# A change to a kernel

A Trainium2 kernel in raw Bass. Each change is traced through the code before it is run; then its result is given, and at the end why.

## The inputs

The reference program's inputs, by name, type and shape:

~~~text
x: float32 [12500, 128]
src: int32 [412500]
dst: int32 [412500]
edge_attr_64: float32 [412500, 64]
edge_weight: float32 [412500]
L0_gnn_W_msg_w: float32 [128, 192]
L0_gnn_W_msg_b: float32 [128]
L0_gnn_W_msg2_w: float32 [128, 128]
L0_gnn_W_msg2_b: float32 [128]
L0_gnn_W_apply_w: float32 [128, 256]
L0_gnn_W_apply_b: float32 [128]
L1_gnn_W_self: float32 [128, 128]
L1_gnn_b_self: float32 [128]
L1_gnn_W_nb: float32 [128, 128]
L1_gnn_b_nb: float32 [128]
L1_gnn_gamma: float32 [128]
L1_gnn_beta: float32 [128]
~~~

## The kernel

This version passes the check below. Parts that the changes do not touch are left out, as marked.

~~~python
import concourse.bass as bass
from concourse import mybir
from contextlib import ExitStack
F32 = mybir.dt.float32
BF16 = mybir.dt.bfloat16
I32 = mybir.dt.int32
ALU = mybir.AluOpType
ACT = mybir.ActivationFunctionType
AX = mybir.AxisListType
ds = bass.ds
P = 128
N = 12500
E = 412500
DE = 64
G = 4
T = -(-E // (P * G)) * G
EP = T * P
NG = T // G
NBODY = NG // 8
NPOOL = -(-NG // 8)
NBATCH = -(-(N + P) // (P * G))
NT = NBATCH * G
LAST = NT - G
NLAST = (N - LAST * P) // G
NP = NT * P
LEN = EP // P
PARTS = 8
BIG = 3.4028234e38
LN_EPS = 1e-5
NORM_EPS = 1e-9
# ... lines 31 to 37 stand in the diff
    self_rows = nc.dram_tensor("self_rows", (NP, P), F32, kind="Internal").ap()
    coef_flat = [nc.dram_tensor(n, (EP,), F32, kind="Internal").ap() for n in ("inv_flat", "alpha_flat")]
    with ExitStack() as ctx:
        def sb(name, shape, dt=F32):
            return ctx.enter_context(nc.sbuf_tensor(name, shape, dt))
        def sem(name):
            return ctx.enter_context(nc.semaphore(name))
# ... lines 45 to 58 stand in the diff
        ones_b = sb("ones_b", [P, P], BF16)
        bias3 = sb("bias3", [P, 4, P], BF16)
        onec = sb("onec", [P, 1])
        zeroc = sb("zeroc", [P, 1])
        eps = sb("eps", [P, 1])
        stat6 = sb("stat6", [P, NT, 6])
        mean = sb("mean", [P, NT])
        var = sb("var", [P, NT])
        sc_a = sb("sc_a", [P, NT])
# ... lines 68 to 73 stand in the diff
        def bias_rows(n):
            return bias3[:, bias_at[n]:bias_at[n] + 1, :].to_broadcast([P, G, P])
        def over4(n):
            return brow[:, BS.index(n):BS.index(n) + 1, :].to_broadcast([P, G, P])
# ... lines 78 to 86 left out
        def batch(c):
            return ds(c * (G * P), G * P)
        def q_rows(c):
            return xq[:, ds(c * G, G), :]
        def q_tile(c, t):
            return flat(xq[:, ds(c * G + t, 1), :])
        def u_tile(c, t):
            return acc[:, ds(c * (G * P) + t * P, P)]
        def of_tile(arr, c, t):
            return arr[:, ds(c * G + t, 1)]
        def scan_arrays(room):
            halo = room[:, 0:LEN + 2].bitcast(I32)
            eq = room[:, 3 * LEN + 2:3 * LEN + 2 + (LEN + 2) // 2].bitcast(BF16)[:, 0:LEN + 1]
            return halo, room[:, 0:LEN], room[:, LEN + 2:2 * LEN + 2], room[:, 2 * LEN + 2:3 * LEN + 2], eq
        cnt_arrays = scan_arrays(acc)
        soft_arrays = scan_arrays(flat(xq[:, :, :]))
# ... lines 103 to 109 stand in the diff
        ht_in, sums_in, h2_out = place[4], place[2:4], place[6:10]
        h2_in, h2t, self_out = place[8:10], place[0:2], place[4:6]
        squares, self_in, fin = place[6:8] + place[2:4], place[4:6] + place[8:10], place[0:2]
        banks = [ctx.enter_context(nc.psum_tensor(f"bank{i}", [P, G * P], F32)) for i in range(8)]
        ps_z, ps_m1t, ps_m2, ps_agg = banks[0:2], banks[2:4], banks[4:6], banks[6:8]
        ps_nb = banks[2:6]
        names = """weights_loaded counts_in_loaded soft_in_loaded tile_arrays_loaded pad_zeroed constants_made
            vector_order pool_order pool_turns vector_turns
            bias_ready var0_ready root0_ready normed0_ready normed0_turned ht0_ready p_in_psum p_ready
# ... lines 119 to 137 stand in the diff
        def each(eng, count, body):
            body(0)
            with eng.Fori(1, count) as c:
                body(c)
        def rounds(eng, body, slots, lag=0):
            for c in range(slots):
                body(c, c, 0)
            with eng.Fori(1, NBATCH // slots) as i:
                for h in range(slots):
                    body(slots * i + h, h, i)
            for c in range(NBATCH // slots * slots, NBATCH + lag):
# ... lines 149 to 151 left out
        def used(slots, h):
            return (NBATCH - 1 - h) // slots + 1
        def has(c, lag=0):
            return not isinstance(c, int) or 0 <= c - lag < NBATCH
        def before(c, h, i):
            return c - 1, 1 - h, (i if h else i - 1)
        def bodies(eng, body, between=(), beside=None):
            between = dict(between)
            body(0)
            at = 1
            for stop in [*sorted(between), PRE]:
                if stop > at:
                    with eng.Fori(at, stop) as i:
                        body(i)
                at = stop
# ... lines 167 to 170 left out
            with eng.Fori(PRE + 1, PRE + NBATCH - 1) as i:
                beside(i)
            beside(PRE + NBATCH - 1)
            with eng.Fori(PRE + NBATCH, NBODY) as i:
                body(i)
            for i in range(NBODY, NPOOL + 1):
                body(i)
        def live(i, k, lag):
            return not isinstance(i, int) or 0 <= 8 * i + k - lag < NG
        class Order:
            def __init__(self, eng, s):
                self.eng, self.s, self.start, self.n = eng, s, 0, 0
            def link(self, ins):
                self.n += 1
                ins.then_inc(self.s, 1)
                self.eng.wait_ge(self.s, self.start + self.n)
            def rounds(self, body, slots):
# ... lines 188 to 193 left out
                self.start, self.n = start + NBATCH, 0
        CHUNKS1 = [range(0, 6), range(6, 12), range(12, 18), range(18, 23), range(23, NBATCH)]
        def columns(arr, chunk):
            return arr[:, chunk[0] * G:(chunk[-1] + 1) * G]
# ... lines 198 to 202 left out
        def _(sp):
# ... lines 204 to 207 left out
            def table_rows(table, c):
                return table[ds(c * (G * P), G * P), :].rearrange("(p t) f -> p t f", t=G)
            def last_rows(table):
                return table[LAST * P:N, :].rearrange("(p t) f -> p t f", t=G)
            sp.dma_start(cnt_arrays[0], dst_halo).then_inc(S["counts_in_loaded"], 16)
            sp.dma_start(by_batch(0, parts[1]), tiled(x, 0, parts[1])).then_inc(s_x[0], 16)
            sp.dma_start(brow[:, :, :].rearrange("p k f -> p (k f)"), rows.partition_broadcast(P)).then_inc(S["weights_loaded"], 16)
            for n in range(1, 4):
                sp.dma_start(by_batch(parts[n], parts[n + 1]), tiled(x, parts[n], parts[n + 1])).then_inc(s_x[n], 16)
# ... lines 217 to 226 stand in the diff
                    sp.dma_start(ht_rows[ds(c * P, P), :], ht0[h]).then_inc(S2["ht_stored"][h], 16)
                if has(c, 1):
                    c, h, i = before(c, h, i)
                    sp.wait_ge(S["p_ready"], c + 1)
                    sp.dma_start(table_rows(p_table, c), four(p_out[h])).then_inc(S2["p_stored"][h], 16)
# ... lines 232 to 234 left out
                tot = (cnt_arrays, soft_arrays)[n][3]
                sp.dma_start(coef_flat[n].rearrange("(p l) -> p l", p=P), tot).then_inc(S["scalars_stored"], 16)
            def stage_scalars(n):
                whole = T // P
# ... lines 239 to 248 stand in the diff
                if later(c):
                    sp.wait_ge(S["pre_added"], c)
                sp.dma_start(ht_in, ht_rows[ds(c * P, P), :]).then_inc(S["ht_loaded"], 16)
                if not isinstance(c, int) or c < NBATCH - 1:
                    sp.dma_start(xq[:, ds(c * G, G), :], table_rows(x, c)).then_inc(S["x_reloaded"], 16)
                else:
                    sp.dma_start(xq[0:NLAST, LAST:NT, :], last_rows(x)).then_inc(S["x_reloaded"], 16)
            def edges0(i, beside=None):
# ... lines 257 to 279 stand in the diff
            at = 1
            def reuse_x():
                sp.wait_ge(S["pad_zeroed"], 2)
                stage_scalars(1)
                loads0(PRE)
            for stop, what in ((2, load_soft), (at_step[-1] + 1, lambda: store_scalars(1)), (PRE, reuse_x)):
                with sp.Fori(at, stop) as i:
                    loads0(i)
                at = stop
                what()
            with sp.Fori(PRE + 1, PRE + NBATCH - 1) as i:
                edges0(i, i - PRE)
            loads0(PRE + NBATCH - 1)
# ... lines 293 to 301 stand in the diff
            rounds(sp, store_h2, 4)
            for h in range(4):
                sp.wait_ge(S2["h2_stored"][h], 16 * used(4, h))
            def beside1(c, h, i):
                if has(c):
                    if later(c, 2):
                        sp.wait_ge(S["h2_turned"], c - 1)
                    sp.dma_start(four(h2_in[h]), table_rows(h_table, c)).then_inc(S2["h2_loaded"][h], 16)
                if has(c, 2):
                    sp.wait_ge(S["self_ready"], c - 1)
# ... lines 312 to 322 stand in the diff
                if later(c, 4):
                    sp.wait_ge(S["u_ready"], c - 3)
                sp.dma_start(four(self_in[h]), table_rows(self_rows, c)).then_inc(S2["self_loaded"][h], 16)
            rounds(sp, load_self, 4)
            def store_out(c, h, i):
                sp.wait_ge(S["fin_ready"], c + 1)
                if isinstance(c, int) and c == NBATCH - 1:
                    sp.dma_start(last_rows(out), four(fin[h])[0:NLAST, :, :]).then_inc(S2["out_stored"][h], 16)
                else:
                    sp.dma_start(table_rows(out, c), four(fin[h])).then_inc(S2["out_stored"][h], 16)
            pairs(sp, store_out)
            for h in range(2):
                sp.wait_ge(S2["out_stored"][h], 16 * used(2, h))
        @block.gpsimd
        def _(pool):
            pool.memset(xq[:, LAST:NT, :], 0.0).then_inc(S["pad_zeroed"], 1)
            pool.memset(ident[:, :], 0.0).then_inc(S["pool_order"], 1)
            pool.iota(iota[:, :], [[1, P]], base=0, channel_multiplier=0,
                      allow_small_or_imprecise_dtypes=True).then_inc(S["constants_made"], 1)
            pool.memset(ones_b[:, :], 1.0).then_inc(S["constants_made"], 1)
# ... lines 343 to 355 stand in the diff
                        if k == 0 or later(i):
                            pool.sem_inc(S["pool_turns"], 1)
                        if not live(i, 4 * h + k, 0):
                            break
                        for j in range(G):
                            pool.indirect_dma_start(
                                out=rows_ring[:, 16 * h + G * k + j, :], out_offset=None, in_=table[:, :],
                                in_offset=bass.IndirectOffsetOnAxis(ap=idx[:, h, G * k + j:G * k + j + 1], axis=0),
                            ).then_inc(s_rows[layer][4 * h + k], 16)
            pool.wait_ge(S["bias_ready"], 1)
            for h in range(2):
                pool.wait_ge(S2["p_stored"][h], 16 * used(2, h))
                pool.wait_ge(S2["ht_stored"][h], 16 * used(2, h))
            each(pool, NBODY, lambda i: gather(0, p_table, i))
            gather(0, p_table, NBODY)
            with pool.Fori(0, NBATCH) as c:
                pool.wait_ge(S["x1_in_psum"], c + 1)
                pool.sem_inc(S["pool_turns"], 1)
                pool.tensor_copy(acc[:, batch(c)], zeroc[:, :].to_broadcast([P, G * P])).then_inc(S["sums_zeroed1"], 1)
            for h in range(4):
                pool.wait_ge(S2["h2_stored"][h], 16 * used(4, h))
            each(pool, NBODY, lambda i: gather(1, h_table, i))
            gather(1, h_table, NBODY)
            with pool.Fori(0, NBATCH) as c:
                pool.wait_ge(S["centred_ready"], c + 1)
                pool.sem_inc(S["pool_turns"], 1)
                u4 = four(acc[:, batch(c)])
# ... lines 383 to 389 stand in the diff
                if has(c):
                    act.wait_ge(S["normed0_turned"], c + 1)
                    if later(c, 2):
                        act.wait_ge(S["p_in_psum"], c - 1)
                        act.wait_ge(S2["ht_stored"][h], 16 * i)
                    act.activation(ht0[h], ps_z[h][:, :], ACT.Relu).then_inc(S["ht0_ready"], 1)
                if has(c, 1):
                    c, h, i = before(c, h, i)
                    act.wait_ge(S["p_in_psum"], c + 1)
                    if later(c, 2):
# ... lines 400 to 405 stand in the diff
                    width = min(512, T - 512 * q)
                    act.activation(coef[:, 512 * q:512 * q + width], ps_m1t[q % 2][:, 0:width], ACT.Copy).then_inc(S["coef_filled"], 1)
            act.wait_ge(S["counts_made"], 1)
            at0, at1 = 2 * LEN + 2, 3 * LEN + 2
            for a, b_ in ((0, at0), (at1, NP)):
                act.activation(acc[:, a:b_], zeroc[:, :].to_broadcast([P, b_ - a]), ACT.Copy).then_inc(S["sums_zeroed0"], 1)
            act.wait_ge(S["dloc_ready"], 1)
            act.wait_ge(S["scalars_stored"], 16)
            act.activation(acc[:, at0:at1], zeroc[:, :].to_broadcast([P, at1 - at0]), ACT.Copy).then_inc(S["sums_zeroed0"], 1)
            fill(0)
            def layer0(i):
                for k in range(8):
                    if live(i, k, 0):
                        g, slot = 8 * i + k, k % 2
                        act.wait_ge(S["m1t_in_psum"], g + 1)
                        if later(g, 2):
                            act.wait_ge(S["m2_in_psum"], g - 1)
                        act.activation(m1t_sb[slot], ps_m1t[slot][:, :], ACT.Relu).then_inc(S["m1t_ready"], 1)
                    if live(i, k, 1):
                        g, slot = 8 * i + k - 1, (k + 1) % 2
                        act.wait_ge(S["m2_in_psum"], g + 1)
# ... lines 427 to 436 stand in the diff
                        act.wait_ge(read, c - 1)
                    act.activation(sums_in[h], acc[:, batch(c)], ACT.Copy).then_inc(copied, 1)
                pairs(act, body)
            fill(1)
            def scaled_rows(dst, src, c, func):
                for t in range(G):
                    at = c * G + t
                    ins = act.activation(dst(t), src(t), func, bias=mean[:, at:at + 1], scale=sc_a[:, at:at + 1])
                return ins
            for n, chunk in enumerate(CHUNKS1):
                act.wait_ge(S["var1_ready"], n + 1)
                act.activation(columns(sc_a, chunk), columns(var, chunk), ACT.Sqrt, bias=eps[:, :], scale=1.0 / P).then_inc(S["root1_ready"], 1)
                act.wait_ge(S["scale1_ready"], n + 1)
                for c in chunk:
                    h = c % 4
# ... lines 452 to 467 stand in the diff
                    act.wait_ge(S["norms_in_psum"], c - 3)
                act.activation(squares[h], acc[:, batch(c)], ACT.Square).then_inc(S["squares_ready"], 1)
            rounds(act, norms, 4)
            act.wait_ge(S["norms_in_psum"], NBATCH)
# ... lines 472 to 478 left out
        def _(dve):
            order = Order(dve, S["vector_order"])
            link = order.link
            def row_stats(src, c):
                dve.sem_inc(S["vector_turns"], 1)
                for t in range(G):
                    ins = dve.bn_stats(flat(stat6[:, ds(c * G + t, 1), :]), src(c, t))
                return ins
            def mean_and_var():
                me, se, mo, so = (stat6[:, :, n] for n in (1, 2, 4, 5))
                link(dve.tensor_tensor(mean[:, :], me, mo, ALU.subtract))
# ... lines 490 to 494 left out
                link(dve.tensor_scalar(mean[:, :], mean[:, :], 0.5, None, ALU.mult))
            def normalise(dst, src, c, scale):
                for t in range(G):
# ... lines 498 to 504 stand in the diff
            def scan(dst, mask, data, op0, op1, initial, back, n):
                way = slice(None, None, -1) if back else slice(None)
                for a, z in cuts(n)[way]:
                    link(dve.tensor_tensor_scan(dst[:, a:z][:, way], mask[:, a:z][:, way], data[:, a:z][:, way], initial, op0, op1))
                    initial = dst[:, a:a + 1] if back else dst[:, z - 1:z]
            def carried_scan(dst, mask, data, op0, op1, initial, back, n):
# ... lines 511 to 515 left out
                dve.sem_inc(S["ends_ready"], 1)
                dve.wait_ge(S["ends_turned"], n)
                link(dve.tensor_copy(rowk[0:1, 0:2 * P], ps_z[0][0:1, 0:2 * P]))
                dve.sem_inc(S["ends_read"], 1)
# ... lines 520 to 527 left out
                dve.sem_inc(S["carry_ready"], 1)
                dve.wait_ge(S["carry_turned"], n)
                link(dve.tensor_copy(keep[:, 3:4], ps_z[1][:, 0:1]))
                dve.sem_inc(S["carry_read"], 1)
# ... lines 532 to 553 left out
            dve.sem_inc(S["counts_made"], 1)
            for n in range(4):
                dve.wait_ge(s_x[n], 16 if n < 3 else 32)
                with dve.Fori(parts[n] // (3 * G), parts[n + 1] // (3 * G)) as c:
                    for third in range(3):
                        row_stats(q_tile, 3 * c + third)
            row_stats(q_tile, NBATCH - 1)
# ... lines 561 to 567 stand in the diff
            link(dve.tensor_scalar(bias_parts, split, ident[:, 0:1], None, ALU.mult))
            link(dve.tensor_tensor(rest, biases, split, ALU.subtract))
            for part in (1, 2):
                link(dve.tensor_copy(split, rest))
                link(dve.scalar_tensor_tensor(bias_parts, split, ident[:, part:part + 1], bias_parts, ALU.mult, ALU.add))
                if part == 1:
                    link(dve.tensor_tensor(rest, rest, split, ALU.subtract))
            dve.sem_inc(S["bias_ready"], 1)
            dve.wait_ge(S["root0_ready"], 1)
            link(dve.reciprocal(sc_a[:, :], sc_a[:, :]))
            def norm0(c, h, i):
                if later(c, 2):
                    dve.wait_ge(S["normed0_turned"], c - 1)
# ... lines 581 to 588 stand in the diff
                dve.wait_ge(S["soft_in_loaded"], 32)
                equalities(soft_arrays, PARTS)
                for a, z in cuts(PARTS):
                    link(dve.tensor_scalar(lim[:, a:z], same_before[:, a:z], 2.0, -1.0, ALU.mult, ALU.add))
                    link(dve.tensor_scalar(lim[:, a:z], lim[:, a:z], BIG, None, ALU.mult))
            def less_max():
                for a, z in cuts(PARTS):
                    dve.tensor_tensor(wgt[:, a:z], wgt[:, a:z], tot[:, a:z], ALU.subtract).then_inc(S["less_max_ready"], 1)
# ... lines 597 to 606 left out
            steps = [limits,
                     lambda: forward(soft_arrays, lim, wgt, ALU.min, ALU.max, -BIG, PARTS),
                     lambda: back_over(soft_arrays, PARTS),
                     less_max,
                     lambda: None,
# ... lines 612 to 627 stand in the diff
                        if later(gs * G + j):
                            dve.wait_ge(added, gs * G + j)
# ... lines 630 to 643 stand in the diff
                dve.wait_ge(S["pre_in_psum"], c + 1)
                dve.wait_ge(S["x_reloaded"], 16 * c + 16)
# ... lines 646 to 651 stand in the diff
                mu, v = columns(mean, chunk), columns(var, chunk)
                link(dve.tensor_tensor(mu, me, mo, ALU.subtract))
                link(dve.scalar_tensor_tensor(v, mu, P / 4.0, mu, ALU.mult, ALU.mult))
                link(dve.tensor_tensor(v, v, se, ALU.add))
# ... lines 656 to 660 left out
            def x1_scale(n, chunk):
                r, mu = columns(sc_a, chunk), columns(mean, chunk)
# ... lines 663 to 666 left out
            for n, chunk in enumerate(CHUNKS1):
                for c in chunk:
                    if c + 1 < NBATCH:
                        x1_sum(c + 1)
                    dve.wait_ge(S["x1_added"], c + 1)
                    for t in range(G):
                        ins = dve.bn_stats(stat6[:, c * G + t, :], xq[:, c * G + t, :])
                    if n and c == chunk[0]:
                        x1_scale(n - 1, CHUNKS1[n - 1])
                link(ins)
                mu, v, me, mo, so = raw_stats(n, chunk)
                link(dve.tensor_tensor(mu, me, mo, ALU.add))
                dve.tensor_tensor(v, v, so, ALU.add).then_inc(S["var1_ready"], 1)
# ... lines 680 to 687 stand in the diff
                layer1(i)
                dve.tensor_tensor(q_rows(i), q_rows(i), over4("beta"), ALU.add)
            each(dve, NBATCH, beside1)
            with dve.Fori(NBATCH, NBODY) as i:
                layer1(i)
            for i in range(NBODY, NPOOL + 1):
# ... lines 694 to 697 left out
            def u_rows(c, h, i):
                if has(c):
                    dve.wait_ge(S["nb_in_psum"], c + 1)
                    dve.wait_ge(S2["self_loaded"][h], 16 * i + 16)
                for t in range(G) if has(c) else ():
                    ins = dve.scalar_tensor_tensor(u_tile(c, t), ps_nb[h][:, t * P:(t + 1) * P], of_tile(sc_a, c, t),
                                                   four(self_in[h])[:, t, :], ALU.mult, ALU.add)
                if has(c):
                    ins.then_inc(S["u_ready"], 1)
# ... lines 707 to 724 left out
            def last(c, h, i):
                if has(c):
                    normalise(lambda t: u_tile(c, t), u_tile, c, sc_a).then_inc(S["centred_ready"], 1)
                if has(c, 2):
                    dve.wait_ge(S["scaled_ready"], c - 1)
                    if later(c, 4):
                        dve.wait_ge(S2["out_stored"][h], 16 * (i - 1))
# ... lines 732 to 736 left out
            with dve.Fori(2, NBATCH // 2) as i:
                for h in range(2):
                    last(2 * i + h, h, i)
            for c in range(NBATCH // 2 * 2, NBATCH + 2):
                last(c, c % 2, c // 2)
        @block.tensor
        def _(pe):
            def turn(dst, src):
                for d, s in zip(tiles(dst), src):
                    ins = pe.transpose(d, s, ident[:, :])
                return ins
            def products(dst, pairs_of, bias=None):
                if bias is not None:
                    pe.matmul(four(dst), ones_b[:, :], bias_rows(bias), start=True, stop=False)
                for t in range(G):
                    for n, (left, right) in enumerate(pairs_of):
                        ins = pe.matmul(tiles(dst)[t], left[t], right[t] if isinstance(right, list) else right,
                                        start=bias is None and n == 0,
                                        stop=n == len(pairs_of) - 1 and (bias is None or t == G - 1))
                return ins
            def carry(n, back):
                pe.wait_ge(S["ends_ready"], n)
                pe.matmul(ps_z[0][0:1, 0:P], keep[:, 2:3], ident[:, :], start=True, stop=True)
                pe.matmul(ps_z[0][0:1, P:2 * P], keep[:, back:back + 1], ident[:, :], start=True, stop=True).then_inc(S["ends_turned"], 1)
                pe.wait_ge(S["carry_ready"], n)
                at = (3 if back else 2) * P
# ... lines 763 to 772 stand in the diff
                    pe.wait_ge(S["normed0_ready"], c + 1)
                    if later(c, 2):
                        pe.wait_ge(S["ht0_ready"], c - 1)
                    turn(ps_z[h][:, :], [normed0[h][:, t, :] for t in range(G)]).then_inc(S["normed0_turned"], 1)
                if has(c, 1):
                    c, h, i = before(c, h, i)
                    pe.wait_ge(S["ht0_ready"], c + 1)
                    if later(c, 2):
                        pe.wait_ge(S["p_ready"], c - 1)
                    products(ps_m1t[h][:, :], [(tiles(ht0[h]), w["wn"])], "b_msg").then_inc(S["p_in_psum"], 1)
            pairs(pe, table_p, lag=1)
            def fill(n):
                pe.wait_ge(S["scalars_staged"], 32 * n + 32)
                for q in range(FILLS):
                    if n * FILLS + q > 1:
                        pe.wait_ge(S["coef_filled"], n * FILLS + q - 1)
                    for j in range(4 * q, min(4 * q + 4, T // P + 1)):
                        h = min(P, T - j * P)
                        ins = pe.transpose(ps_m1t[q % 2][:, (j % 4) * P:(j % 4) * P + h], stage[0:h, j, :], ident[0:h, 0:h])
                    ins.then_inc(S["scalars_turned"], 1)
            fill(0)
            pe.wait_ge(S["coef_filled"], FILLS)
# ... lines 795 to 809 stand in the diff
                        if later(g, 2):
                            pe.wait_ge(S["m2_ready"], g - 1)
                        products(ps_m2[slot][:, :], [(tiles(m1t_sb[slot]), w["w2"])], "b2").then_inc(S["m2_in_psum"], 1)
                    if live(i, k, 2):
                        g, slot = 8 * i + k - 2, k % 2
                        pe.wait_ge(S["m2_ready"], g + 1)
                        pe.wait_ge(S["onehot0_ready"], g + 1)
                        if later(g, 2):
                            pe.wait_ge(S["sums0_added"], 4 * g - 4)
                        products(ps_agg[slot][:, :], [(tiles(m2_sb[slot]), tiles(onehot[:, slot, :]))]).then_inc(S["sums0_in_psum"], 1)
            def layer0_and_pre(i):
# ... lines 821 to 823 left out
                if later(c):
# ... lines 825 to 830 left out
            pe.wait_ge(S["sums0_added"], T)
            pe.wait_ge(S["pre_added"], NBATCH)
            for c in range(NBATCH):
# ... lines 834 to 839 left out
            def layer1(i):
                for k in range(8):
                    if live(i, k, 0):
                        g, slot = 8 * i + k, k % 2
                        pe.wait_ge(s_rows[1][k], 64 * i + 64)
                        pe.wait_ge(S["onehot1_ready"], g + 1)
                        if later(g, 2):
                            pe.wait_ge(S["sums1_added"], 4 * g - 4)
                        products(ps_agg[slot][:, :], [([rows_ring[:, G * k + j, :] for j in range(G)], tiles(onehot[:, slot, :]))]).then_inc(S["sums1_in_psum"], 1)
            def beside1(c, h, i):
                pe.wait_ge(S2["h2_loaded"][h], 16 * i + 16)
                if later(c, 2):
                    pe.wait_ge(S["h2t_ready"], c - 1)
                turn(ps_m1t[h][:, :], tiles(h2_in[h])).then_inc(S["h2_turned"], 1)
                layer1(c)
                pe.wait_ge(S["h2t_ready"], c + 1)
                if later(c, 2):
# ... lines 857 to 859 left out
            with pe.Fori(NBATCH, NBODY) as i:
                layer1(i)
            layer1(NBODY)
            def norms(c, h, i):
                pe.wait_ge(S["squares_ready"], c + 1)
                for t in range(G):
                    ins = pe.matmul(ps_z[0][:, ds(c * G + t, 1)], quarters(squares[h])[t], onec[:, :], start=True, stop=True)
                ins.then_inc(S["norms_in_psum"], 1)
            rounds(pe, norms, 4)
            def neighbours(c, h, i):
                pe.wait_ge(S["nb_sums_copied"], c + 1)
                if later(c, 4):
# ... lines 872 to 878 stand in the diff
    import numpy as np
    import concourse.bacc as bacc
    from concourse.bass_utils import run_bass_kernel_spmd as run
    c = np.ascontiguousarray
    pad = EP - E
    dst_pad = np.pad(np.asarray(dst), (0, pad), constant_values=N)
    src_pad = np.pad(np.asarray(src), (0, pad))
    ends = np.pad(dst_pad, 1, constant_values=-1)
    edges = np.pad(np.asarray(edge_attr_64), ((0, pad), (0, 0)))
# ... lines 888 to 898 stand in the diff
        "we": c(wm[:, P:].T),
        "rows": np.concatenate([np.asarray(v) for v in (L0_gnn_W_msg_b, L0_gnn_W_msg2_b, L0_gnn_W_apply_b, L1_gnn_b_self,
                                                        L1_gnn_b_nb, L1_gnn_gamma, L1_gnn_beta)]),
    }
    nc = bacc.Bacc("TRN2", target_bir_lowering=False, num_devices=1)
    ins = [nc.dram_tensor(f"in_{n}", arrays[n].shape, mybir.dt.from_np(arrays[n].dtype), kind="ExternalInput").ap() for n in _ARGS]
    out = nc.dram_tensor("rows_out", (N, P), F32, kind="ExternalOutput").ap()
    gnn(nc, *ins, out)
    r = run(nc, [{f"in_{n}": arrays[n] for n in _ARGS}], core_ids=[0])
    return r.results[0]["rows_out"]
~~~

## The check

Each version is built for the chip and then run in the instruction-level simulator with its race detector on. The run must end, and the outputs must be finite and agree with the reference within bounds. A version can fail by a data race, a semaphore race, a deadlock, NaN or inf, wrong values, a read of memory that it has not written, or a refusal by the build. The simulator fills memory that was never written with NaN and refuses most reads of bytes that still belong to an earlier tile. The race detector takes semaphore waits and drains, with what follows from them, as order. Queue order serves between TensorE's matmuls and transposes, except in the row-tile case below; on another engine it does not order a compute instruction's write after an earlier compute instruction's read, whatever the distance. It also counts as data races, when nothing orders them, two engines on one PSUM bank and 32-partition quadrant, reads included; two matmuls from different row tiles of one tiling mode into one bank and quadrant; and two Pool instructions in which different Q7 cores both read or both write the same 16 partitions, the cores being counted from each operand's start partition. A wait on an engine's compute instruction covers its earlier compute instructions. Most reads of SBUF or PSUM bytes last written under another tensor's name are refused, padding included.

## Change 1, to the kernel above

~~~diff
--- before.py
+++ after.py
@@ -31,7 +31,7 @@
 FILLS = -(-T // 512)
 WS = ["wn", "wa1", "w2", "wa2", "wself", "wnb"]
 BS = ["b_msg", "b2", "b_apply", "b_self", "b_nb", "gamma", "beta"]
-def gnn(nc, x, edge_t, src_ring, dst_halo, dst_tiles, tile_base, weight_flat, mats, we, rows, out):
+def gnn(nc, x, edge_t, src_cols, dst_halo, dst_tiles, tile_base, weight_flat, mats, we, rows, out):
     p_table = nc.dram_tensor("p_table", (NP, P), F32, kind="Internal").ap()
     h_table = nc.dram_tensor("h_table", (NP, P), F32, kind="Internal").ap()
     ht_rows = nc.dram_tensor("ht_rows", (NBATCH * P, G * P), F32, kind="Internal").ap()
@@ -45,14 +45,15 @@
         acc = sb("acc", [P, NP])
         xq = sb("xq", [P, NT, P])
         work = sb("work", [P, (10 * G + T // P + 1) * P])
-        dloc = sb("dloc", [P, T])
-        coef = sb("coef", [P, T])
-        base = sb("base", [1, T], I32)
+        hot_cols = sb("hot_cols", [P, 2, NPOOL * 8 * G])
+        hot_now = sb("hot_now", [P, 2, 8 * G])
+        src_all = sb("src_all", [P, 2 * NPOOL * 16], I32)
+        base_now = sb("base_now", [1, 2, 4 * G], I32)
         rows_ring = sb("rows_ring", [P, 8 * G, P])
         idx = sb("idx", [P, 2, 4 * G], I32)
         onehot = sb("onehot", [P, 2, G * P])
         wmat = sb("wmat", [P, len(WS), P])
-        we_sb = sb("we_sb", [DE, P])
+        we_sb = sb("we_sb", [P, P])
         brow = sb("brow", [P, len(BS), P])
         ident = sb("ident", [P, P])
         iota = sb("iota", [P, P])
@@ -68,6 +69,7 @@
         sc_b = sb("sc_b", [P, NT])
         keep = sb("keep", [P, 4])
         rowk = sb("rowk", [1, 4 * P])
+        dloc, coef = hot_cols[:, 0, 0:T], hot_cols[:, 1, 0:T]
         w = {n: wmat[:, i, :] for i, n in enumerate(WS)}
         b = {n: brow[:, i, :] for i, n in enumerate(BS)}
         bias_at = {n: i for i, n in enumerate(("b_msg", "b2", "b_apply", "b_sn"))}
@@ -103,7 +105,7 @@
         place = [work[:, 512 * n:512 * n + 512] for n in range(10)]
         stage = four(work[:, 10 * 512:])
         wgt = work[:, 10 * 512:10 * 512 + LEN]
-        ef_ring, m1t_sb, m2_sb = work[0:DE, 0:2048], place[6:8], place[8:10]
+        ef_ring, m1t_sb, m2_sb = [work[DE * h:DE * h + DE, 0:2048] for h in range(2)], place[6:8], place[8:10]
         ring4 = [rows_ring[:, 4 * n:4 * n + 4, :] for n in range(6)]
         normed0, ht0, p_out = ring4[0:2], [flat(r) for r in ring4[2:4]], [flat(r) for r in ring4[4:6]]
         rest, split = flat(rows_ring[:, 24:28, :]), flat(rows_ring[:, 28:30, :]).bitcast(BF16)
@@ -119,19 +121,19 @@
             ends_ready ends_turned ends_read carry_ready carry_turned carry_read
             less_max_ready exp_ready scalars_ready scalars_stored
             scalars_staged scalars_turned coef_filled sums_zeroed0 dloc_ready x_reloaded
-            counts_made m1t_in_psum m1t_ready m2_in_psum m2_ready onehot0_ready sums0_in_psum sums0_added
+            cols_ready idx0_ready idx1_ready src_loaded counts_made m1t_in_psum m1t_ready m2_in_psum m2_ready onehot0_ready sums0_in_psum sums0_added
             ht_loaded pre_in_psum pre_added x1_in_psum x1_added var1_ready root1_ready scale1_ready h2_ready sums_zeroed1
             h2_turned h2t_ready self_in_psum self_ready
             onehot1_ready sums1_in_psum sums1_added
             squares_ready norms_in_psum norm_root_ready nb_sums_copied nb_in_psum u_ready
             unit_arg_ready unit_root_ready var2_ready root2_ready centred_ready scaled_ready fin_ready""".split()
         S = {n: sem(n) for n in names}
-        pair_names = "ht_stored p_stored h2_loaded self_stored out_stored edges_loaded idx0_loaded idx1_loaded"
+        pair_names = "ht_stored p_stored h2_loaded self_stored out_stored edges_loaded bases0_loaded bases1_loaded"
         S2 = {n: [sem(f"{n}_{h}") for h in range(2)] for n in pair_names.split()}
         S2 |= {n: [sem(f"{n}_{h}") for h in range(4)] for n in ("h2_stored", "self_loaded")}
         s_x = [sem(f"x_loaded_{n}") for n in range(4)]
         s_rows = [[sem(f"rows{layer}_gathered_{k}") for k in range(8)] for layer in range(2)]
-        s_idx = [S2["idx0_loaded"], S2["idx1_loaded"]]
+        s_idx = [S["idx0_ready"], S["idx1_ready"]]
         block = ctx.enter_context(nc.Block())
         def later(c, lag=1):
             return not isinstance(c, int) or c >= lag
@@ -217,10 +219,11 @@
             sp.wait_ge(S["pad_zeroed"], 1)
             sp.dma_start(xq[0:NLAST, LAST:NT, :], last_rows(x)).then_inc(s_x[3], 16)
             sp.dma_start(wmat[:, :, :], mats.rearrange("k p f -> p k f")).then_inc(S["weights_loaded"], 16)
-            sp.dma_start(we_sb[:, :], we).then_inc(S["weights_loaded"], 16)
-            sp.dma_start(dloc[:, :].bitcast(I32), dst_tiles).then_inc(S["tile_arrays_loaded"], 16)
-            sp.dma_start(coef[:, :].bitcast(I32), tile_base.partition_broadcast(P)).then_inc(S["tile_arrays_loaded"], 16)
-            sp.dma_start(base[0:1, :], tile_base.rearrange("(a t) -> a t", a=1)).then_inc(S["tile_arrays_loaded"], 16)
+            for h in range(2):
+                sp.dma_start(we_sb[DE * h:DE * h + DE, :], we).then_inc(S["weights_loaded"], 16)
+            sp.dma_start(src_all[:, :], src_cols).then_inc(S["src_loaded"], 16)
+            sp.dma_start(dloc.bitcast(I32), dst_tiles).then_inc(S["tile_arrays_loaded"], 16)
+            sp.dma_start(coef.bitcast(I32), tile_base[2 * G:2 * G + T].partition_broadcast(P)).then_inc(S["tile_arrays_loaded"], 16)
             def store_p(c, h, i):
                 if has(c):
                     sp.wait_ge(S["ht0_ready"], c + 1)
@@ -239,10 +242,10 @@
                 sp.wait_ge(S["scalars_stored"], 16 * n + 16)
                 sp.dma_start(stage[:, 0:whole, :], coef_flat[n][0:whole * P * P].rearrange("(b t e) -> t b e", t=P, e=P)).then_inc(S["scalars_staged"], 16)
                 sp.dma_start(stage[0:T - whole * P, whole, :], coef_flat[n][whole * P * P:EP].rearrange("(t e) -> t e", e=P)).then_inc(S["scalars_staged"], 16)
-            def load_idx(layer, half, h, turn=None):
-                for k in range(4) if turn is not None else ():
-                    sp.wait_ge(s_rows[layer][4 * h + k], 64 * turn)
-                sp.dma_start(idx[:, h, :], src_ring[ds(half, 1), :, :].rearrange("a p t -> (a p) t")).then_inc(s_idx[layer][h], 16)
+            def load_bases(layer, i, h):
+                if later(i):
+                    sp.wait_ge(S[f"sums{layer}_added"], 4 * (8 * i + 4 * h - 6))
+                sp.dma_start(base_now[0:1, h, :], tile_base[ds((2 * i + h) * 16, 16)].rearrange("(a t) -> a t", a=1)).then_inc(S2[f"bases{layer}_loaded"][h], 16)
             def loads0(i):
                 edges0(i, i - PRE if isinstance(i, int) and 0 <= i - PRE < NBATCH else None)
             def load_pre(c):
@@ -257,23 +260,14 @@
                 for h in range(2):
                     if h and beside is not None:
                         load_pre(beside)
-                    half = 2 * i + h
                     if later(i):
-                        load_idx(0, half, h, i)
-                    for c in range(2):
-                        chunk = 2 * half + c
-                        if isinstance(i, int) and 2 * chunk >= NG:
-                            continue
-                        if later(chunk, 2):
-                            sp.wait_ge(S["m1t_in_psum"], 2 * chunk - 2)
-                        sp.dma_start(ef_ring[:, c * 1024:(c + 1) * 1024],
-                                     edge_t[ds(chunk, 1), :, :].rearrange("a p t -> (a p) t")).then_inc(S2["edges_loaded"][c], 16)
+                        sp.wait_ge(S["m1t_in_psum"], 8 * i + 4 * h - 4)
+                    sp.dma_start(ef_ring[h], edge_t[ds(2 * i + h, 1), :, :].rearrange("a p t -> (a p) t")).then_inc(S2["edges_loaded"][h], 16)
+                    load_bases(0, i, h)
             def load_soft():
                 sp.wait_ge(S["coef_filled"], FILLS)
                 sp.dma_start(soft_arrays[0], dst_halo).then_inc(S["soft_in_loaded"], 16)
                 sp.dma_start(wgt, weight_flat.rearrange("(p l) -> p l", p=P)).then_inc(S["soft_in_loaded"], 16)
-            for h in range(2):
-                load_idx(0, h, h)
             store_scalars(0)
             stage_scalars(0)
             loads0(0)
@@ -293,9 +287,9 @@
             with sp.Fori(PRE + NBATCH, NBODY) as i:
                 edges0(i)
             edges0(NBODY)
-            sp.wait_ge(S["m1t_in_psum"], NG)
+            sp.wait_ge(S["sums0_added"], T)
             for h in range(2):
-                load_idx(1, h, h)
+                load_bases(1, 0, h)
             def store_h2(c, h, i):
                 sp.wait_ge(S["h2_ready"], c + 1)
                 sp.dma_start(table_rows(h_table, c), four(h2_out[h])).then_inc(S2["h2_stored"][h], 16)
@@ -312,11 +306,11 @@
                     sp.dma_start(table_rows(self_rows, c - 2), four(self_out[h])).then_inc(S2["self_stored"][h], 16)
                 if later(c):
                     for half in range(2):
-                        load_idx(1, 2 * c + half, half, c)
+                        load_bases(1, c, half)
             pairs(sp, beside1, lag=2)
             with sp.Fori(NBATCH + 2, NPOOL) as i:
                 for h in range(2):
-                    load_idx(1, 2 * i + h, h, i)
+                    load_bases(1, i, h)
             for h in range(2):
                 sp.wait_ge(S2["self_stored"][h], 16 * used(2, h))
             def load_self(c, h, i):
@@ -343,13 +337,14 @@
             pool.memset(onec[:, :], 1.0).then_inc(S["constants_made"], 1)
             pool.memset(eps[:, :], LN_EPS).then_inc(S["constants_made"], 1)
             pool.memset(zeroc[:, :], 0.0).then_inc(S["constants_made"], 1)
+            pool.memset(hot_cols[:, :, T:], 0.0).then_inc(S["constants_made"], 1)
             pool.wait_ge(S["pool_order"], 1)
             pool.affine_select(out=ident[:, :], in_=ident[:, :], compare_op=ALU.not_equal, fill=1.0,
                                base=0, pattern=[[-1, P]], channel_multiplier=1).then_inc(S["constants_made"], 1)
             def gather(layer, table, i):
                 used = (S["m1t_in_psum"], S["sums1_in_psum"])[layer]
                 for h in range(2):
-                    pool.wait_ge(s_idx[layer][h], 16 * i + 16)
+                    pool.wait_ge(s_idx[layer], 2 * i + h + 1)
                     for k in range(4):
                         if later(i):
                             pool.wait_ge(used, 8 * i + 4 * h + k - 7)
@@ -383,7 +378,7 @@
                 pool.tensor_tensor(u4, u4, over4("gamma"), ALU.mult).then_inc(S["scaled_ready"], 1)
         @block.scalar
         def _(act):
-            act.wait_ge(S["constants_made"], 6)
+            act.wait_ge(S["constants_made"], 7)
             act.wait_ge(S["var0_ready"], 1)
             act.activation(sc_a[:, :], var[:, :], ACT.Sqrt, bias=eps[:, :]).then_inc(S["root0_ready"], 1)
             def table_p(c, h, i):
@@ -400,6 +395,11 @@
                         act.wait_ge(S2["p_stored"][h], 16 * i)
                     act.activation(p_out[h], ps_m1t[h][:, :], ACT.Copy).then_inc(S["p_ready"], 1)
             pairs(act, table_p, lag=1)
+            def copy_idx(layer, half, h):
+                act.activation(idx[:, h, :], src_all[:, ds(half * 16, 16)], ACT.Copy).then_inc(s_idx[layer], 1)
+            act.wait_ge(S["src_loaded"], 16)
+            for h in range(2):
+                copy_idx(0, h, h)
             def fill(n):
                 for q in range(FILLS):
                     act.wait_ge(S["scalars_turned"], n * FILLS + q + 1)
@@ -427,10 +427,15 @@
                         if later(g, 2):
                             act.wait_ge(S["sums0_in_psum"], g - 1)
                         act.activation(m2_sb[slot], ps_m2[slot][:, :], ACT.Relu).then_inc(S["m2_ready"], 1)
+                    if k % 4 == 3 and (not isinstance(i, int) or i < NBODY):
+                        copy_idx(0, 2 * i + k // 4 + 2, k // 4)
             def exponentials():
                 act.wait_ge(S["less_max_ready"], PARTS)
                 act.activation(wgt, wgt, ACT.Exp).then_inc(S["exp_ready"], 1)
             bodies(act, layer0, {at_step[4]: exponentials})
+            act.wait_ge(S["m1t_in_psum"], NG)
+            for h in range(2):
+                copy_idx(1, h, h)
             def copy_sums(copied, read):
                 def body(c, h, i):
                     if later(c, 2):
@@ -452,16 +457,23 @@
                     if c >= 4:
                         act.wait_ge(S2["h2_stored"][h], 16 * (c // 4))
                     scaled_rows(lambda t: four(h2_out[h])[:, t, :], lambda t: xq[:, c * G + t, :], c, ACT.Relu).then_inc(S["h2_ready"], 1)
+            def copy_idx1(i):
+                for half in range(2):
+                    act.wait_ge(S["sums1_in_psum"], 8 * i + 4 * half + 4)
+                    copy_idx(1, 2 * i + half + 2, half)
             def self_part(c, h, i):
                 act.wait_ge(S["h2_turned"], c + 1)
                 if later(c, 2):
                     act.wait_ge(S["self_in_psum"], c - 1)
                 act.activation(h2t[h], ps_m1t[h][:, :], ACT.Copy).then_inc(S["h2t_ready"], 1)
+                copy_idx1(c)
                 act.wait_ge(S["self_in_psum"], c + 1)
                 if later(c, 2):
                     act.wait_ge(S2["self_stored"][h], 16 * i)
                 act.activation(self_out[h], ps_m2[h][:, :], ACT.Copy).then_inc(S["self_ready"], 1)
             pairs(act, self_part)
+            with act.Fori(NBATCH, NBODY) as i:
+                copy_idx1(i)
             act.wait_ge(S["sums1_added"], T)
             def norms(c, h, i):
                 if later(c, 4):
@@ -498,7 +510,7 @@
                     ins = dve.tensor_scalar(dst(t), src(c, t), of_tile(mean, c, t), of_tile(scale, c, t), ALU.subtract, ALU.mult)
                 return ins
             link(dve.memset(rowk[:, :], 0.0))
-            dve.wait_ge(S["constants_made"], 6)
+            dve.wait_ge(S["constants_made"], 7)
             carries = [0]
             def cuts(n):
                 return [(i * LEN // n, (i + 1) * LEN // n) for i in range(n)]
@@ -561,7 +573,7 @@
             link(dve.memset(keep[:, 2:3], 0.0))
             mean_and_var()
             dve.sem_inc(S["var0_ready"], 1)
-            dve.wait_ge(S["weights_loaded"], 48)
+            dve.wait_ge(S["weights_loaded"], 64)
             link(dve.tensor_tensor(b["b_self"], b["b_self"], b["b_nb"], ALU.add))
             biases, bias_parts = flat(brow[:, 0:4, :]), flat(bias3[:, :, :])
             link(dve.tensor_copy(split, biases))
@@ -581,8 +593,8 @@
                 normalise(lambda t: normed0[h][:, t, :], q_tile, c, sc_a).then_inc(S["normed0_ready"], 1)
             pairs(dve, norm0)
             dve.reciprocal(cnt_arrays[3], cnt_arrays[3]).then_inc(S["scalars_ready"], 1)
-            dve.wait_ge(S["tile_arrays_loaded"], 48)
-            dve.tensor_tensor(dloc[:, :], dloc[:, :].bitcast(I32), coef[:, :].bitcast(I32), ALU.subtract).then_inc(S["dloc_ready"], 1)
+            dve.wait_ge(S["tile_arrays_loaded"], 32)
+            dve.tensor_tensor(dloc, dloc.bitcast(I32), coef.bitcast(I32), ALU.subtract).then_inc(S["dloc_ready"], 1)
             _, lim, fwd, tot, eq = soft_arrays
             same_before = eq[:, 0:LEN]
             def limits():
@@ -612,16 +624,24 @@
                      forward_sums,
                      lambda: back_over(soft_arrays, PARTS),
                      lambda: invert(0), lambda: invert(1), lambda: invert(2), lambda: invert(3)]
-            def bases(group):
+            def bases(h, k):
                 _, at = nc.values_load_multi_w_load_instructions(
-                    base[0:1, ds(G * group, G)], engines=[mybir.EngineType.DVE], min_val=0, max_val=N,
+                    base_now[0:1, h, G * k:G * k + G], engines=[mybir.EngineType.DVE], min_val=0, max_val=N,
                     skip_runtime_bounds_check_because="destinations are nodes or N")
                 return at
-            def sums_and_onehots(i, k, lag_sum, lag_hot, in_psum, added, hot):
+            def columns_of(i):
+                dve.tensor_copy(hot_now[:, :, :], hot_cols[:, :, ds(i * (8 * G), 8 * G)]).then_inc(S["cols_ready"], 1)
+            def sums_and_onehots(layer, i, k, lag_sum, lag_hot, in_psum, added, hot):
                 adds, hots = live(i, k, lag_sum), live(i, k, lag_hot)
                 gs, gh = 8 * i + k - lag_sum, 8 * i + k - lag_hot
+                if hots and k == 0:
+                    dve.wait_ge(S["cols_ready"], layer * NPOOL + i + 1)
+                    dve.sem_inc(S["vector_turns"], 1)
+                if k % 4 == 0 and (adds or live(i, k + 2, lag_sum)):
+                    dve.wait_ge(S2[f"bases{layer}_loaded"][k // 4], 16 * i + 16)
+                    dve.sem_inc(S["vector_turns"], 1)
                 if adds:
-                    at = bases(gs)
+                    at = bases(k // 4, k % 4)
                     dve.wait_ge(in_psum, gs + 1)
                 for j in range(G):
                     if adds:
@@ -630,14 +650,18 @@
                         win = acc[:, ds(at[j], P)]
                         dve.tensor_tensor(win, win, ps_agg[k % 2][:, j * P:(j + 1) * P], ALU.add).then_inc(added, 1)
                     if hots:
-                        t = gh * G + j
-                        ins = dve.tensor_scalar(onehot[:, k % 2, j * P:(j + 1) * P], iota[:, :], dloc[:, ds(t, 1)], coef[:, ds(t, 1)],
+                        t = G * k + j
+                        ins = dve.tensor_scalar(onehot[:, k % 2, j * P:(j + 1) * P], iota[:, :], hot_now[:, 0, t:t + 1], hot_now[:, 1, t:t + 1],
                                                 ALU.is_equal, ALU.mult)
                 if hots:
                     ins.then_inc(hot, 1)
+                if k == 7 and live(i, 8, 0):
+                    dve.wait_ge(hot, 8 * i + 8)
+                    dve.sem_inc(S["vector_turns"], 1)
+                    columns_of(i + 1)
             def layer0(i):
                 for k in range(8):
-                    sums_and_onehots(i, k, 2, 0, S["sums0_in_psum"], S["sums0_added"], S["onehot0_ready"])
+                    sums_and_onehots(0, i, k, 2, 0, S["sums0_in_psum"], S["sums0_added"], S["onehot0_ready"])
             def layer0_and_pre(i):
                 c = i - PRE
                 layer0(i)
@@ -646,6 +670,7 @@
                 dve.tensor_tensor(q_rows(c), q_rows(c), four(ps_z[0][:, :]), ALU.add).then_inc(S["pre_added"], 1)
             dve.wait_ge(S["coef_filled"], FILLS)
             dve.wait_ge(S["sums_zeroed0"], 3)
+            columns_of(0)
             bodies(dve, layer0, [*zip(at_step, steps), (at_step[-1] + 3, clear_last_tiles)], beside=layer0_and_pre)
             def raw_stats(n, chunk):
                 me, se, mo, so = (stat6[:, chunk[0] * G:(chunk[-1] + 1) * G, j] for j in (1, 2, 4, 5))
@@ -680,8 +705,9 @@
             x1_scale(n, chunk)
             def layer1(i):
                 for k in range(8):
-                    sums_and_onehots(i, k, 2, 0, S["sums1_in_psum"], S["sums1_added"], S["onehot1_ready"])
+                    sums_and_onehots(1, i, k, 2, 0, S["sums1_in_psum"], S["sums1_added"], S["onehot1_ready"])
             dve.wait_ge(S["coef_filled"], 2 * FILLS)
+            columns_of(0)
             dve.wait_ge(S["sums_zeroed1"], NBATCH)
             dve.sem_inc(S["vector_turns"], 1)
             def beside1(i):
@@ -763,10 +789,10 @@
                 pe.matmul(ps_z[1][:, 0:1], rowk[0:1, at:at + P], onec[0:1, 0:1], start=True, stop=True).then_inc(S["carry_turned"], 1)
                 pe.wait_ge(S["ends_read"], n)
                 pe.wait_ge(S["carry_read"], n)
-            pe.wait_ge(S["constants_made"], 6)
+            pe.wait_ge(S["constants_made"], 7)
             carry(1, 0)
             carry(2, 1)
-            pe.wait_ge(S["weights_loaded"], 48)
+            pe.wait_ge(S["weights_loaded"], 64)
             pe.wait_ge(S["bias_ready"], 1)
             def table_p(c, h, i):
                 if has(c):
@@ -795,15 +821,14 @@
             def layer0(i):
                 for k in range(8):
                     if live(i, k, 0):
-                        g, slot, c = 8 * i + k, k % 2, k // 2 % 2
+                        g, slot, half, at = 8 * i + k, k % 2, k // 4, k % 4 * 512
                         pe.wait_ge(s_rows[0][k], 64 * i + 64)
                         if later(g, 2):
                             pe.wait_ge(S["m1t_ready"], g - 1)
                         for j in range(G):
                             pe.matmul(tiles(ps_m1t[slot])[j], rows_ring[:, G * k + j, :], ident[:, :], start=j == 0, stop=False, is_transpose=True)
-                        pe.wait_ge(S2["edges_loaded"][c], 32 * i + 16 * (k // 4) + 16)
-                        at = c * 1024 + slot * 512
-                        pe.matmul(ps_m1t[slot][:, :], we_sb[:, :], ef_ring[:, at:at + 512], start=False, stop=True).then_inc(S["m1t_in_psum"], 1)
+                        pe.wait_ge(S2["edges_loaded"][half], 16 * i + 16)
+                        pe.matmul(ps_m1t[slot][:, :], we_sb[DE * half:DE * half + DE, :], ef_ring[half][:, at:at + 512], start=False, stop=True).then_inc(S["m1t_in_psum"], 1)
                     if live(i, k, 1):
                         g, slot = 8 * i + k - 1, (k + 1) % 2
                         pe.wait_ge(S["m1t_ready"], g + 1)
@@ -872,7 +897,7 @@
                     pe.wait_ge(S["u_ready"], c - 3)
                 products(ps_nb[h][:, :], [(quarters(sums_in[h % 2]), w["wnb"])]).then_inc(S["nb_in_psum"], 1)
             rounds(pe, neighbours, 4)
-_ARGS = ["x", "edge_t", "src_ring", "dst_halo", "dst_tiles", "tile_base", "weight_flat", "mats", "we", "rows"]
+_ARGS = ["x", "edge_t", "src_cols", "dst_halo", "dst_tiles", "tile_base", "weight_flat", "mats", "we", "rows"]
 def kernel(x, src, dst, edge_attr_64, edge_weight, L0_gnn_W_msg_w, L0_gnn_W_msg_b, L0_gnn_W_msg2_w, L0_gnn_W_msg2_b,
            L0_gnn_W_apply_w, L0_gnn_W_apply_b, L1_gnn_W_self, L1_gnn_b_self, L1_gnn_W_nb, L1_gnn_b_nb, L1_gnn_gamma,
            L1_gnn_beta):
@@ -888,11 +913,11 @@
     wm, wa = np.asarray(L0_gnn_W_msg_w), np.asarray(L0_gnn_W_apply_w)
     arrays = {
         "x": c(x),
-        "edge_t": c(edges.reshape(EP // 1024, 1024, DE).transpose(0, 2, 1)),
-        "src_ring": c(np.pad(src_pad, (0, NPOOL * 32 * P - EP)).reshape(NPOOL * 2, 16, P).transpose(0, 2, 1)),
+        "edge_t": c(np.pad(edges, ((0, 2 * NPOOL * 2048 - EP), (0, 0))).reshape(2 * NPOOL, 2048, DE).transpose(0, 2, 1)),
+        "src_cols": c(np.pad(src_pad, (0, NPOOL * 32 * P - EP)).reshape(NPOOL * 32, P).T),
         "dst_halo": np.stack([ends[p * LEN:p * LEN + LEN + 2] for p in range(P)]),
         "dst_tiles": c(dst_pad.reshape(T, P).T),
-        "tile_base": c(dst_pad.reshape(T, P)[:, 0]),
+        "tile_base": np.pad(dst_pad.reshape(T, P)[:, 0], (2 * G, NPOOL * 32 - T)),
         "weight_flat": np.pad(np.asarray(edge_weight), (0, pad)),
         "mats": np.stack([wm[:, :P].T, wa[:, :P].T, np.asarray(L0_gnn_W_msg2_w).T, wa[:, P:].T,
                           np.asarray(L1_gnn_W_self), np.asarray(L1_gnn_W_nb)]),
~~~

### Trace

1. Hunks in order.
- Signature and `_ARGS`: `src_ring` becomes `src_cols`.
- Buffers: `dloc`, `coef`, `base` give way to `hot_cols`, `hot_now`, `src_all`, `base_now`; `we_sb` has 128 partitions; `dloc`/`coef` become views.
- `ef_ring` becomes two 64-partition halves of `work`.
- Semaphores: `cols_ready`, `idx0_ready`, `idx1_ready`, `src_loaded` and `bases*_loaded` added; `idx*_loaded` removed.
- SP: loads of `we` twice, `src_all` and bases; edges loaded once per half trip.
- Pool: pad memset; `constants_made` 7; gather waits on `s_idx[layer]`.
- ACT: `copy_idx` and `copy_idx1`.
- DVE: `columns_of`, new waits; `weights_loaded` 64, `tile_arrays_loaded` 32.
- PE: edge matmul on rows 0 or 64.
- Host: new layouts and padding.

2. Constants: T = 3224, EP = 412672, NG = 806, NBODY = 100, NPOOL = 101, NBATCH = 25, NT = 100, LEN = 3224.
Space per partition, in bytes: `acc` 51200, `xq` 51200, `work` 8448·4 = 33792, `hot_cols` 25856, `hot_now` 256, `src_all` 12928, `base_now` 128, `rows_ring` 16384, `idx` 128, `onehot` 4096, `wmat` 3072, `we_sb` 512, `brow` 3584, `ident` and `iota` 1024, `ones_b` 256, `bias3` 1024, three columns 12, `stat6` 2400, four [P, NT] arrays 1600, `keep` 16, `rowk` 2048. The total is 211516, against about 208 KiB = 212992 that the Trainium skill's SBUF page calls usable. The old three arrays took 38688 and the four new ones take 39168, so growth is 480 bytes. It fits, even with small padding.

3. Are all bytes of `hot_cols` written before `columns_of(0)`? Columns 0..3223 come from the `dloc` subtraction and `fill(0)`. The eight pad columns come from `pool.memset(hot_cols[:, :, T:], 0.0)`. DVE waits `constants_made` 7: iota, ones_b, onec, eps, zeroc, pad, affine_select are seven increments. DVE's own `dloc` write reaches it through `dloc_ready`, ACT's wait on it before `fill(0)`, and `coef_filled` ≥ FILLS. The last copy, `columns_of(100)`, takes 3200..3231 of 3232.

4. `hot_now` has one slot. Is it rewritten under its readers? At k = 7 of trip i, `dve.wait_ge(hot, 8 * i + 8)` counts every one-hot through that trip before the copy. For i = 0 the value is 8; for i = 99, 800. At i = 100 `live(100, 8, 0)` asks 808 < 806, so there is no copy. `cols_ready` reaches 101 in layer 0 and 102 at layer 1's `columns_of(0)`, matching `layer * NPOOL + i + 1`. That last copy follows the layer 0 readers because DVE waited for `sums0_in_psum` 806, and PE waited for `onehot0_ready` 806 first. The read after write is held by the `cols_ready` wait.

5. Could `fill(1)` overwrite `coef` while `columns_of(100)` reads it? The trip-100 one-hots wait on that copy's `cols_ready`; PE waits on the one-hots. ACT observes m2 and m1t progress, and PE stands on `sums0_added` T before the next stage. Its `scalars_turned` then precedes ACT's writes. PE's `fill(1)` call lies in left-out lines, but the printed `pe.wait_ge(S["sums0_added"], T)` comes after layer 0 and DVE's final sums come after the copy.

6. Bases: slot h of trip i carries elements (2i+h)·16..+15 of an array with 8 leading zeros, hence groups 8i+4h−2 to 8i+4h+1. DVE uses group 8i+k−2 at `bases(k // 4, k % 4)`; these agree. The last read ends at 3232 of 8+3224+8 = 3240. The coefficient broadcast slice 8..3231 is exactly T.
Reuse waits for 4(8i+4h−6): at i = 1, h = 0, eight adds, groups 0 and 1, the only ones slot 0 served. At h = 1, 24 adds, groups 0..5. At i = 100, h = 1, 3192 adds, groups 0..797; slot 1 of trip 99 ended with 797. The register loads precede the adds that use them, so the increments cover the reads.

7. Does DVE miss a base arrival? At i = 0, k = 0 `live(0, 2, 2)` is true, so it waits 16. At i = 101 neither condition holds and no wait is left unmet. Layer 1 loads trip 0 first, trips 1..26 in `pairs(..., lag=2)`, trips 27..100 in the Fori. The first overwrite follows `sums0_added` T. One DMA per slot is in flight per semaphore.

8. Edges: 202·2048 = 413696 rows, a pad of 1024 after EP. Half h reload waits `m1t_in_psum` ≥ 8i+4h−4, and the half's last old group is 8i+4h−5. PE waits `16 * i + 16` and reads `k % 4 * 512`. The upper partitions of columns 0..2047 belong to `place[0:4]`, which the printed names give to `h2t`, `fin`, `sums_in`, `squares`, all later.

9. Row tiles: K = 64 now alternates between rows 0 and 64, and `ps_m1t[slot]` receives both. Can group 8i+2 (rows 0) and 8i+4 (rows 64), both slot 0, race? Before 8i+4 PE waits `m1t_ready` ≥ 8i+3, which ACT raises after reading group 8i+2's finished bank. Thus a semaphore separates them. Within one group the transposes use the full 128 rows, another tiling mode. Operands both start at 64, a legal position by the Trainium skill's TensorE page. `weights_loaded` counts brow, mats and two we loads: 64.

10. Index copies: `src_cols` column t holds tile t; half·16 gives the old ring contents, ending at 3232. Node numbers below 2^24 pass ACT's fp32 exactly. Overwrite at k = 3 follows `m1t_in_psum` 8i+4, which PE gave after `s_rows[0][0..3]` reached 64i+64. At k = 7 the same holds for ring slots 4..7. Counts: 2 + 2·100 = 202, and Pool's last wait is 2·100+1+1 = 202. Layer 1: 2 + 25·2 + 75·2 = 202, each copy after `sums1_in_psum`. Its first two follow `m1t_in_psum` NG.

11. Is there a cycle? SP's trip i base wait needs DVE step 8i+4h−5, which needs edges of trip i−1 only. `load_pre` waits for `pre_added` of the previous batch, in trip i−1. In layer 1, ACT's `copy_idx1(c)` waits for PE's `layer1(c)`, which precedes PE's wait for the self product; rows for c come from indices copied in trip c−1. SP issues bases for c after `self_ready` c−1, raised in ACT's part c−2. DVE in trip c then has both halves. No edge points back.

12. Removed waits: SP's `s_rows` waits guarded only `idx`, now ACT's. SP's `m1t_in_psum` NG is implied by `sums0_added` T. The semaphore total, near 120, stays below the 256 on the core, of which some are reserved.

13. Nothing failing was found. The riskiest access is the one-slot `hot_now` rewrite, closed by `dve.wait_ge(hot, 8 * i + 8)`; next is the ACT overwrite of `idx`, closed by `m1t_in_psum`. Left-out lines and the builder's acceptance of the int32 ACT copy remain a residual doubt. The forecast is a pass.

Verdict before the run: it passes the check (chance of passing: 82 in 100).

### Result

The version passed the check. It also gave the right result on a Trainium2 chip.

## Why change 1 passed

A near version failed with a data race:

~~~text
RaceCondition: Single-core race (core 0)
WRITE(hot_now) without proper synchronization with prior op READ(hot_now) which is DVE instruction #294, but this WRITE is only synchronized with DVE instructions through #293.
Prior Instruction I-3767 : DVE TensorScalarPtr out=[dt.float32@onehot_set+768:[[1024, 128], [1, 128]]] in=[dt.float32@iota_set:[[128, 128], [1, 128]], dt.float32@hot_now_set+30:[[64, 128], [1, 1]], dt.float32@hot_now_set+62:[[64, 128], [1, 1]]] op0=AluOpType.is_equal reverse0=False op1=AluOpType.mult reverse1=False apply_transpose=False is_tensor_scalar_addr=False is_scalar_tensor_tensor=False is_tensor_tensor_scan=False negate_second_output=False 
[cut]
~~~

From that version to this one:

~~~diff
--- before.py
+++ after.py
@@ -631,6 +631,5 @@
                 return at
             def columns_of(i):
-                if not isinstance(i, int) or i < NPOOL:
-                    dve.tensor_copy(hot_now[:, :, :], hot_cols[:, :, ds(i * (8 * G), 8 * G)]).then_inc(S["cols_ready"], 1)
+                dve.tensor_copy(hot_now[:, :, :], hot_cols[:, :, ds(i * (8 * G), 8 * G)]).then_inc(S["cols_ready"], 1)
             def sums_and_onehots(layer, i, k, lag_sum, lag_hot, in_psum, added, hot):
                 adds, hots = live(i, k, lag_sum), live(i, k, lag_hot)
@@ -657,5 +656,7 @@
                 if hots:
                     ins.then_inc(hot, 1)
-                if k == 7:
+                if k == 7 and live(i, 8, 0):
+                    dve.wait_ge(hot, 8 * i + 8)
+                    dve.sem_inc(S["vector_turns"], 1)
                     columns_of(i + 1)
             def layer0(i):
~~~

The easiest place to break is `hot_now`. It has one slot, which `columns_of(i + 1)` rewrites at k = 7 of each trip on the same engine whose one-hots have just read it. The near version made that copy right after the k = 7 one-hots. Its message names the pair: a write of `hot_now` against DVE instruction #294, a one-hot reading `hot_now` at +30 and +62. With `t = G * k + j`, 30 is k = 7, j = 2.

The write was ordered only through #293. Likely #293 is the add of j = 2, covered by `dve.wait_ge(added, gs * G + j)` at j = 3; the one-hot issued after that add carries no increment.

In the passing version `dve.wait_ge(hot, 8 * i + 8)` stands before the copy. Each trip through 99 raises `hot` eight times, on the j = 3 one-hot of each k, so the value is met only once the last k = 7 one-hot is done, and that covers the earlier ones.

The deciding rule comes from the check's text: outside TensorE, queue order does not order a compute instruction's write after an earlier compute instruction's read, and a wait on an engine's compute instruction covers its earlier compute instructions. `live(i, 8, 0)` drops the copy at trip 100, since 808 is not below 806.

The trace in hindsight. Step 4 decided it: it asked whether the one-slot `hot_now` is rewritten under its readers and closed that with `dve.wait_ge(hot, 8 * i + 8)`, the line the near version lacked. Recounted: 8 at trip 0, 800 at trip 99, and `cols_ready` 101 in layer 0, then 102. The sums of steps 2, 6, 8 and 10 also hold: 211516 bytes, 3192 adds, 413696 rows, 202 copies.



Step 5 rested partly on left-out PE lines. The pass settles the doubt of step 13 about the builder accepting the int32 ACT copy; the reported chip run gave the right result as well. Whether the near version's race would harm a chip: not run.

To carry over. When a change stages per-trip operands in a single-slot buffer that one vector engine both reads and rewrites, check that a wait on the increment of the last reader or of a later compute instruction of that engine, or an explicit drain, stands before the rewrite; a wait on interleaved adds may stop short of the final reads.
